# A change to a kernel

A Trainium2 kernel in raw Bass. Each change is traced through the code before it is run; then its result is given, and at the end why.

## The inputs

From the reference program:

~~~python
kernel_name = 'mk_gnn_preln_d4_gnn_r8_98f856'
~~~

The reference program's inputs, by name, type and shape:

~~~text
x: float32 [6250, 256]
src: int32 [100000]
dst: int32 [100000]
edge_type_11: int32 [100000]
L0_gnn_W_l: float32 [256, 256]
L0_gnn_W_r: float32 [256, 256]
L0_gnn_att: float32 [4, 64]
L0_gnn_bias: float32 [256]
L0_gnn_W1: float32 [256, 256]
L0_gnn_b1: float32 [256]
L0_gnn_W2: float32 [256, 256]
L0_gnn_b2: float32 [256]
L0_gnn_gamma1: float32 [256]
L0_gnn_beta1: float32 [256]
L0_gnn_gamma2: float32 [256]
L0_gnn_beta2: float32 [256]
L1_gnn_weight: float32 [256, 256]
L1_gnn_bias: float32 [256]
L1_gnn_alpha: float32 [11, 1]
L2_gnn_W1_msg: float32 [256, 256]
L2_gnn_b1_msg: float32 [256]
L2_gnn_W1_self: float32 [256, 256]
L2_gnn_b1_self: float32 [256]
L2_gnn_W2_msg: float32 [256, 256]
L2_gnn_b2_msg: float32 [256]
L2_gnn_W2_self: float32 [256, 256]
L2_gnn_b2_self: float32 [256]
L3_gnn_W_u: float32 [8, 256]
L3_gnn_b_u: float32 [8]
L3_gnn_W_v: float32 [8, 256]
~~~

## The kernel

This version passes the check below. Parts that the changes do not touch are left out, as marked.

~~~python
from contextlib import ExitStack
import numpy as np
import concourse.bass as bass
from concourse import mybir
F32 = mybir.dt.float32
I32 = mybir.dt.int32
BF16 = mybir.dt.bfloat16
ALU = mybir.AluOpType
ACT = mybir.ActivationFunctionType
AX = mybir.AxisListType
P = 128
N, D, E = (6250, 256, 100000)
NT = -(-N // P)
NP = NT * P
# ... lines 15 to 17 left out
PAIRS = ET // 2
NV = PAIRS + NT - 1
S = 2 * NV
SB = -(-S // P)
SP_ = SB * P
VP = SP_ // 2
VG = 4
NU = NV // VG
# ... lines 26 to 32 stand in the diff
RELS = 11
LN_EPS = BN_EPS = 1e-05
BIG = 1e+30
GT = 7
# ... lines 37 to 40 left out
class Count:
    def __init__(self, sem):
        self.sem, self.base = (sem, 0)
class U:
    def __init__(self, val, c):
        self.val, self.c = (val, c)
class Turn:
    def __init__(self, val, c, total, inside):
        self.val, self.c, self.total, self.inside = val, c, total, inside
    def has(self, lag):
        return self.inside or 0 <= self.c - lag < self.total
    def at(self, lag):
        return U(self.val - lag, self.c - lag)
def turns(eng, total, body, lag, steady=None, written_out=False):
# ... lines 55 to 70 left out
def build(nc, t, out):
    with ExitStack() as top:
        made = {}
        def own(name):
            made[name] = made.get(name, 0) + 1
            return name if made[name] == 1 else f'{name}_{made[name]}'
        def sb(name, shape, dt=F32, ctx=top):
            return ctx.enter_context(nc.sbuf_tensor(own(name), shape, dt))
        def bank(name, ctx):
            return ctx.enter_context(nc.psum_tensor(own(name), [P, 512], F32))
# ... lines 81 to 87 stand in the diff
        def part(region, at, shape):
            n = int(np.prod(shape))
            v = region[:, at:at + n]
            if len(shape) == 2:
                v = v.rearrange('p (a b) -> p a b', b=shape[1])
            elif len(shape) == 3:
                v = v.rearrange('p (a b c) -> p a b c', b=shape[1], c=shape[2])
            return v
        A256, B256, C256 = (tiles(A, D), tiles(B, D), tiles(C, D))
        ident = sb('ident', [P, P])
        iota = sb('iota', [P, P])
        gidx = sb('gidx', [P, ET], I32)
        rel = sb('rel', [P, S])
# ... lines 101 to 106 stand in the diff
        nmr = sb('nmr', [P, NT])
        deg = sb('deg', [P, NT])
# ... lines 109 to 111 left out
        def dram(name, shape, dt=F32):
            return nc.dram_tensor(name, shape, dt).ap()
        T0, T1, T2, T3 = (dram(f'table{i}', [NP, D]) for i in range(4))
# ... lines 115 to 119 left out
        et_d = dram('edge_tile_of_step', [P, SB])
        wgt_d = dram('weights_by_step', [P, S])
# ... lines 122 to 133 stand in the diff
        tr_full = [sem(f's_tr_full{b}') for b in (0, 1)]
        lhs_full = [sem(f's_lhs_full{b}') for b in (0, 1)]
        mid_full = [sem(f's_mid_full{b}') for b in (0, 1)]
# ... lines 137 to 143 stand in the diff
        slot_kept = [sem(f's_slot_kept{b}') for b in range(RING)]
        aux_full = [sem(f's_aux_full{b}') for b in (0, 1)]
        aux_free = [sem(f's_aux_free{b}') for b in (0, 1)]
        ping, pong, stats_done = (sem('s_ping'), sem('s_pong'), sem('s_stats'))
# ... lines 148 to 154 stand in the diff
        def of_visits(eng, table, v0, regs, top):
            eng.load(regs, table[0:1, bass.ds(v0, len(regs))])
            return [eng.snap(r, min_val=0, max_val=top) for r in regs]
        def registers(eng, name, n):
            name = own(f'r_{name}')
            return [eng.alloc_register(f'{name}_{k}') for k in range(n)]
        def at_tile(view, v):
            return view[:, bass.ds(v, 1), :].rearrange('p a c -> p (a c)')
# ... lines 163 to 173 left out
        with ExitStack() as ctx:
            pss = [bank(f'ps_m{i}', ctx) for i in range(2)]
            keys_i = part(A, 0, [ET]).bitcast(I32)
            keys = part(A, 800, [PAIRS])
# ... lines 178 to 197 left out
            with phase() as block:
# ... lines 199 to 249 left out
                def _(v):
# ... lines 251 to 268 left out
                    v.tensor_tensor(keys, keys, lane, ALU.add).then_inc(own_v, 1)
                    v.wait_ge(own_v, 1)
                    v.sem_inc(own_v, -1)
                    v.tensor_scalar(step_i, step_i, 1, None, ALU.logical_shift_right).then_inc(own_v, 1)
# ... lines 273 to 275 left out
                    v.wait_ge(own_v, 1)
# ... lines 277 to 282 stand in the diff
                        v.sem_inc(own_v, -1)
                    v.tensor_tensor(ntf, visit, pair, ALU.subtract)
                    v.tensor_scalar(pair, pair, float(PAIRS - 1), None, ALU.min).then_inc(own_v, 1)
# ... lines 286 to 305 left out
                    for c in range(SB):
# ... lines 307 to 311 left out
                        v.tensor_copy(visits[0:1, 1, c * 64:(c + 1) * 64], pss[1][0:1, 2 * P:3 * P].rearrange('p (k two) -> p k two', two=2)[:, :, 0]).then_inc(own_v, 1)
# ... lines 313 to 315 left out
                    v.tensor_scalar(visits[0:1, 4, :], visits[0:1, 1, :], 2 * RG0 - 1, None, ALU.bitwise_and)
# ... lines 317 to 323 stand in the diff
                    v.tensor_scalar(visits[0:1, 3, :], visits[0:1, 1, :], 1, None, ALU.logical_shift_right).then_inc(own_v, 1)
# ... lines 325 to 327 left out
                    v.wait_ge(hot_full[1], 1)
                    v.sem_inc(hot_full[1], -1)
# ... lines 330 to 367 left out
                def _(te):
# ... lines 369 to 387 left out
                        te.transpose(pss[0][:, 2 * P:3 * P], wrow[:, c, :], ident[:, :]).then_inc(tr_full[0], 1)
# ... lines 389 to 398 stand in the diff
                            v.bn_stats(st[:, bass.ds(u.val, 1), :].rearrange('p a c -> p (a c)'), at_tile(view, u.val))
# ... lines 400 to 431 left out
                    def _(a):
# ... lines 433 to 439 stand in the diff
                mb = sb('mid_bias', [P, 2], F32, ctx) if mid_bias else None
                hs = sb('src_tile', [P, 2, nsrc, D], F32, ctx)
                hT = sb('src_tile_T', [P, 2, 2 * nsrc, P], F32, ctx)
                uT = sb('mid_T', [P, 2, 2, P], F32, ctx) if mid_bias else None
                psT = [bank(f'psT{b}', ctx) for b in (0, 1)]
                psO = [bank(f'psO{b}', ctx) for b in (0, 1)]
                psM = [bank(f'psM{b}', ctx) for b in (0, 1)]
# ... lines 447 to 452 stand in the diff
                        sp.sem_inc(aux_full[0], 1)
                        sp.sem_inc(aux_full[1], 1)
                        if save:
                            for g in range(GT):
                                sp.wait_ge(s_add.sem, 2 + (g + 1) * GT + s_add.base)
                                for table, view in save:
                                    sp.dma_start(table[g * GT * P:(g + 1) * GT * P, :].rearrange('(t p) c -> p t c', p=P), view[:, g * GT:(g + 1) * GT, :]).then_inc(s_st.sem, 16)
                                    s_st.base += 16
                            sp.wait_ge(s_st.sem, s_st.base)
# ... lines 462 to 556 left out
                    def _(v):
# ... lines 558 to 579 left out
                        elif self_stages:
# ... lines 581 to 587 left out
                            for t_ in turns(v, NT, 8, 3):
# ... lines 589 to 594 left out
# ... lines 595 to 601 stand in the diff
                        def _(g):
                            gpsimd(g, rows)
                s_add.base += NT + 2
        def ln_pre(view, keep=None):
            def pre(a, u, hs):
# ... lines 607 to 615 left out
        def segment_softmax(LG, logits, heads, room, peak=None, beside=None, by_step=False):
# ... lines 617 to 628 left out
            with ExitStack() as ctx:
                carry = sb('carry', [P, SB, 3, H], F32, ctx)
                dstrow = sb('dstrow', [P, SB, P], F32, ctx)
                ps = [bank(f'ps_s{b}', ctx) for b in (0, 1)]
# ... lines 633 to 637 left out
                        def _(sp):
                            if h0 == 0:
                                load(sp, dstrow[:, :, :], dst_d.rearrange('p (c e) -> p c e', e=P))
                                if by_step:
                                    load(sp, valid, step_d.rearrange('p (c e) -> p c e', e=P))
                                    load(sp, etcol, et_d, allow_slow_non_contiguous=True)
                                loaded(sp)
                                sp.sem_inc(aux_full[0], 1)
# ... lines 646 to 874 left out
                        def _(a):
                            if beside:
                                beside(a)
                            for h in range(H):
                                a.wait_ge(ping, 1)
                                a.sem_inc(ping, -1)
                                x = a.activation(RL[:, h], RL[:, h], ACT.Exp)
                            x.then_inc(hot_full[0], 1)
# ... lines 883 to 886 left out
        def rows_count(name, n=2):
            return [Count(sem(f's_rows_{name}{b}')) for b in range(n)]
        def add_visits(v, u, regs, acc, ps, width, nbank):
            nt = of_visits(v, node_of, u.val * VG, regs, NT - 1)
            for j in range(VG):
                v.wait_ge(step_full, 1)
                v.sem_inc(step_full, -1)
                v.wait_ge(s_add.sem, u.val * VG + (j + nbank) + s_add.base)
                dst_ = at_tile(acc, nt[j])
                v.tensor_tensor(dst_, dst_, ps[(u.c * VG + j) % nbank][:, 0:width], ALU.add).then_inc(s_add.sem, 1)
        def zero_acc(v, acc_flat, nbank):
            v.memset(acc_flat, 0.0).then_inc(own_v, 1)
            v.wait_ge(own_v, 1)
            v.sem_inc(own_v, -1)
# ... lines 901 to 908 stand in the diff
                if keep:
                    keep(u, b)
# ... lines 911 to 917 stand in the diff
                sp.sem_inc(ring_free[b], 1)
            for b in range(ring):
                sp.sem_inc(ring_free[b], 1)
# ... lines 921 to 928 left out
        def gather(g, table, rows_of, s_rows, ring, per, free, idx):
# ... lines 930 to 934 left out
            def fetch(u):
                at = u.c % ring * wide
                for half in (0, 1):
# ... lines 938 to 940 left out
                    for j in range(per):
                        column = at + half * per + j
                        g.indirect_dma_start(out=rows_of(b * per + j), out_offset=None, in_=table, in_offset=bass.IndirectOffsetOnAxis(ap=idx[:, column:column + 1], axis=0)).then_inc(s_rows[b].sem, 16)
            for t_ in turns(g, steps, ring, 1):
# ... lines 945 to 947 left out
                if t_.has(0):
# ... lines 949 to 963 stand in the diff
                if own:
                    W = sb('own_weights', [P, 2, D], F32, ctx)
                    ownb = sb('own_bias', [P, D], F32, ctx)
                    h_tile = sb('own_tile', [P, D], F32, ctx)
                    hT = sb('own_T', [P, 2, P], F32, ctx)
                    psH = bank('ps_own_T', ctx)
                    psW = bank('ps_own', ctx)
                def beside(u):
                    return u.c % 2 == 0 and (not isinstance(u.val, int) or u.val // 2 < NT)
                with phase() as block:
                    @block.sync
                    def _(sp):
# ... lines 976 to 980 left out
                        if own:
                            load(sp, W[:, :, :], kchunks(t[own[1]]))
                            load(sp, ownb[:, :], bcast_row(t[own[2]]))
                        if weighted or fold or own:
# ... lines 985 to 991 stand in the diff
                            b = u.c // 2 % 2
                            if beside(u):
                                a.wait_ge(src_free[b], 1)
                                a.sem_inc(src_free[b], -1)
                                a.dma_start(parts[:, b, 0:CHAINS, :], scat.rearrange('(k n) c -> n k c', k=CHAINS)[bass.ds(u.val * (P // 2), P), :, :]).then_inc(s_load[b].sem, 16)
                        def own_fill(u):
                            if beside(u):
                                a.activation(h_tile[:, :], at_tile(own[0], u.val // 2), ACT.Copy).then_inc(mid_full[0], 1)
                        def own_copyT(u):
                            if beside(u):
                                a.wait_ge(tr_full[0], 1)
                                a.sem_inc(tr_full[0], -1)
                                a.activation(hT[:, :, :].rearrange('p k n -> p (k n)'), psH[:, 0:2 * P], ACT.Copy).then_inc(lhs_full[0], 1)
# ... lines 1005 to 1010 left out
                        if fold:
                            for t_ in turns(a, 2 * NT, 4, 0, written_out=True):
# ... lines 1013 to 1034 stand in the diff
                                te.sem_inc(mid_full[0], -1)
                                for k in (0, 1):
                                    x = te.transpose(psH[:, k * P:(k + 1) * P], h_tile[:, k * P:(k + 1) * P], ident[:, :])
                                x.then_inc(tr_full[0], 1)
                        def own_mm(u):
                            if beside(u):
# ... lines 1041 to 1055 stand in the diff
                                te.sem_inc(aux_full[1], -1)
                            for t_ in turns(te, NU, 2, 0, written_out=True):
                                multiply(t_.at(0))
# ... lines 1059 to 1068 stand in the diff
                        if fold:
                            s_add_start(v, NB)
# ... lines 1071 to 1077 stand in the diff
                            else:
                                for j in range(GS):
# ... lines 1080 to 1091 stand in the diff
                                v.wait_ge(s_load[b].sem, u.val // 4 * 16 + 16 + s_load[b].base)
                                v.tensor_reduce(total, parts[:, b].rearrange('p k c -> p c k'), AX.X, ALU.add).then_inc(own_v, 1)
                        def fold_add(u):
                            if beside(u):
# ... lines 1096 to 1102 stand in the diff
                                v.sem_inc(own_v, -1)
# ... lines 1104 to 1136 stand in the diff
            if fold:
                for b in (0, 1):
                    s_load[b].base += 16 * len(range(b, NT, 2))
        def attention_fetch0(LG, attc, room):
            G = part(room, 0, [RG0 * EG, D])
            rows_by = part(room, RG0 * EG * D, [2, GS * P // 2]).bitcast(BF16)
            spread = part(room, RG0 * EG * D + GS * P, [2, GS * P])
            s_rows = rows_count('att0_', RG0)
# ... lines 1145 to 1147 left out
            with ExitStack() as ctx:
                idx = sb('gather_rows', [P, 2 * RG0 * EG], I32, ctx)
# ... lines 1150 to 1154 left out
                with phase() as block:
                    @block.sync
                    def _(sp):
                        sp.wait_ge(ping, 1)
                        sp.sem_inc(ping, -1)
                        for h in range(HEADS0):
                            load(sp, attc[h % 2 * 64:h % 2 * 64 + 64, h // 2, h:h + 1], t['L0_gnn_att'][h:h + 1, :].rearrange('a c -> c a'), allow_slow_non_contiguous=True)
                        loaded(sp)
                        sp.sem_inc(pong, 1)
                        def keep(u, b):
# ... lines 1165 to 1171 stand in the diff
                    @block.scalar
                    def _(a):
                        def rows_in(u):
# ... lines 1175 to 1191 left out
                    def _(te):
                        regs = registers(te, 'nt_att0', VG)
                        def fetch_xr(u):
# ... lines 1195 to 1198 left out
                            nt = te.snap(regs[u.c % VG], min_val=0, max_val=NT - 1)
# ... lines 1200 to 1238 left out
                    def _(v):
# ... lines 1240 to 1251 left out
                        def hots(u):
                            if u.c % VG:
                                return
                            b = u.c // VG % 2
                            v.wait_ge(s_row_in[b], 16)
                            v.sem_inc(s_row_in[b], -16)
                            v.tensor_scalar(spread[:, b, :], rows_by[:, b, :], lane_no[:, 0:1], None, ALU.is_equal).then_inc(hot_ready[b], 1)
# ... lines 1259 to 1295 left out
                        for b in (0, 1):
                            v.wait_ge(aux_free[b], 1)
                            v.sem_inc(aux_free[b], -1)
                            v.wait_ge(row_free[b], 1)
# ... lines 1300 to 1314 stand in the diff
                with phase() as block:
                    @block.sync
                    def _(sp):
                        pairs = registers(sp, f'pair_in_{name}', VG)
                        def back(u):
                            b = u.c % LB
                            pair = of_visits(sp, pair_of, u.val * VG, pairs, PAIRS - 1)
                            sp.wait_ge(back_free[b], 1)
# ... lines 1323 to 1350 left out
                    def _(te):
                        def multiply(u):
# ... lines 1353 to 1357 left out
                            for j in range(VG):
# ... lines 1359 to 1365 left out
                                x.then_inc(step_full, 1)
# ... lines 1367 to 1369 left out
                    def _(v):
                        regs = registers(v, f'nt_{name}', VG)
# ... lines 1372 to 1377 stand in the diff
                        for b in (0, 1):
                            v.sem_inc(slot_kept[b], 1)
                        zero_acc(v, acc_flat, NB)
                        def scale(u):
                            b, lb = (u.c % 2, u.c % LB)
                            pair = of_visits(v, pair_of, u.val * VG, pairs, PAIRS - 1)
                            v.wait_ge(s_back_in[lb], 16 * VG)
                            v.sem_inc(s_back_in[lb], -16 * VG)
# ... lines 1386 to 1412 left out
        def grp(view, u, n=GT):
            return view[:, bass.ds(u.val * n, n), :]
        def column_norm(Y, gamma, beta, finish, scale_, gb, beside=None):
# ... lines 1416 to 1423 left out
                    def _(sp):
                        load(sp, gb[:, 0, :], bcast_row(gamma))
                        load(sp, gb[:, 1, :], bcast_row(beta))
                        if beside:
                            beside(sp)
                        sp.wait_ge(s_in.sem, s_in.base)
                        sp.sem_inc(aux_full[0], 1)
                    @block.gpsimd
                    def _(g):
                        g.memset(ones[:, 0, :], 1.0).then_inc(own_p, 1)
                        g.wait_ge(own_p, 1)
                        g.sem_inc(own_p, -1)
                        g.affine_select(out=ones[:, 1, :], in_=ones[:, 0, :], compare_op=ALU.is_ge, fill=0.0, base=TAIL - 1, pattern=[[0, P]], channel_multiplier=-1).then_inc(own_p, 1)
                        g.wait_ge(own_p, 1)
                        g.sem_inc(own_p, -1)
                        g.sem_inc(hot_full[0], 1)
# ... lines 1440 to 1535 left out
        def scatter_pass(SUP, room, table):
            Q = 4
            NQ = S // Q
            RB = 4
# ... lines 1540 to 1553 left out
                earlier = sb('earlier', [P, 2, Q], F32, ctx)
                idx = sb('idx', [P, RB, Q], I32, ctx)
# ... lines 1556 to 1767 left out
                    def _(g):
                        gather(g, T4, lambda k: G[:, k, :], s_rows, R3, GS, free3, idx)
                    @block.scalar
                    def _(a):
                        def rows_in(u):
                            b = u.c % 2
                            a.wait_ge(row_free[b], 1)
                            a.sem_inc(row_free[b], -1)
                            a.dma_start(rows_by[:, b, :], rrow_d[bass.ds(u.val * GS, GS), :].rearrange('(a q) e -> a (q e)', a=1).partition_broadcast(P).rearrange('p a e -> p (a e)')).then_inc(s_row_in[b], 16)
                        for t_ in turns(a, NU, 2, 0, written_out=True):
                            rows_in(t_.at(0))
# ... lines 1779 to 1802 left out
                        def hots(u):
                            b = u.c % 2
                            v.wait_ge(s_row_in[b], 16)
                            v.sem_inc(s_row_in[b], -16)
                            v.tensor_scalar(spread[:, b, :], rows_by[:, b, :], lane_no[:, 0:1], None, ALU.is_equal).then_inc(hot_full[b], 1)
# ... lines 1808 to 1889 left out
        with ExitStack() as L0:
            LG = sb('logits0', [P, SP_, HEADS0], F32, L0)
            attc = sb('att_cols', [P, 2, HEADS0], F32, L0)
# ... lines 1893 to 1901 stand in the diff
                with phase() as block:
                    @block.sync
                    def _(sp):
                        def group(u):
                            sp.wait_ge(src_free[0], 1)
                            sp.sem_inc(src_free[0], -1)
                            sp.dma_start(xl[:, :, :], T0[bass.ds(u.val * (GT * P), GT * P), :].rearrange('(t p) c -> p t c', p=P)).then_inc(s_load[0].sem, 16)
                        for t_ in turns(sp, GT, GT, 0):
                            group(t_.at(0))
                        sp.wait_ge(s_zero.sem, s_zero.base)
# ... lines 1912 to 1923 left out
                    def _(v):
                        v.sem_inc(src_free[0], 1)
# ... lines 1926 to 1931 stand in the diff
                            v.tensor_scalar(x2[:, :, 0:1], hit, -1.0, BIG, ALU.add, ALU.mult).then_inc(own_v, 1)
# ... lines 1933 to 2019 left out
        dense_loop(1, D, w_ffn, copy_pre, post_ffn, mid_bias=True, nrows=1, prepare=(norm_mult, norm_shift))
# ... lines 2021 to 2034 left out
        def post_support(v, u, ps, rows):
# ... lines 2036 to 2043 stand in the diff
                def norm(u):
                    x = a.activation(at_tile(A256, u.val), at_tile(B256, u.val), ACT.Relu, bias=nmr[:, bass.ds(u.val, 1)], scale=rstd[:, bass.ds(u.val, 1)])
                    if u.c % GT == GT - 1:
                        x.then_inc(res_full[0], 1)
                for t_ in turns(a, NT, GT, 0):
                    norm(t_.at(0))
            @block.sync
            def _(sp):
                for g in range(GT):
                    sp.wait_ge(res_full[0], 1)
                    sp.sem_inc(res_full[0], -1)
# ... lines 2055 to 2063 stand in the diff
                load(sp, rows[:, 0, :], bcast_row(t[f'L2_gnn_b{k}_msg']))
# ... lines 2065 to 2076 stand in the diff
            v.scalar_tensor_tensor(out=y, in0=rows[:, 0, :], scalar=dg, in1=y, op0=ALU.mult, op1=ALU.add).then_inc(own_v, 1)
# ... lines 2078 to 2095 stand in the diff
            LG3 = sb('logits3', [P, SP_, HEADS3], F32, L3)
            SV = sb('dst_scores', [P, NT, HEADS3], F32, L3)
# ... lines 2098 to 2104 left out
            def post_uv(v, u, ps, rows):
                v.tensor_tensor(H4[:, bass.ds(u.val, 1), D:WT].rearrange('p a c -> p (a c)'), ps[:, 0:HEADS3], rows[:, 0, 0:HEADS3], ALU.add)
                return v.tensor_copy(at_tile(SV, u.val), ps[:, HEADS3:2 * HEADS3])
            dense_loop(1, 2 * HEADS3, w_uv, pre_uv, post_uv, nrows=1, save=[(T4, H4)])
# ... lines 2109 to 2115 stand in the diff
                    @block.vector
                    def _(v):
                        def final(u):
                            acc = ACC3[:, bass.ds(u.val * GT, GT), :]
                            v.tensor_scalar(rd[:, :, :], acc[:, :, D:WT], 0.5, None, ALU.max).then_inc(own_v, 1)
# ... lines 2121 to 2175 left out
~~~

## The check

Each version is built for the chip and then run in the instruction-level simulator with its race detector on. The run must end, and the outputs must be finite and agree with the reference within bounds. A version can fail by a data race, a semaphore race, a deadlock, NaN or inf, wrong values, a read of memory that it has not written, or a refusal by the build. The simulator fills memory that was never written with NaN and refuses most reads of bytes that still belong to an earlier tile.

## Change 1, to the kernel above

~~~diff
--- before.py
+++ after.py
@@ -26,7 +26,7 @@
 GS = 2 * VG
 EG = 4
 NEG = ET // EG
-RG, RG0 = (6, 8)
+RG, RG0 = (12, 8)
 EROWS = ET - (SB - 1) * P
 HEADS0, HEADS3 = (4, 8)
 WT = D + HEADS3
@@ -81,7 +81,7 @@
         def sem(name):
             return top.enter_context(nc.semaphore(name))
         A = sb('regionA', [P, NT * 264])
-        B = sb('regionB', [P, NT * 265])
+        B = sb('regionB', [P, NT * 266])
         C = sb('regionC', [P, NT * 264])
         def tiles(region, width, cols=None):
             return region[:, 0:NT * width].rearrange('p (t c) -> p t c', c=width)
@@ -101,6 +101,7 @@
         visits = sb('visits', [1, 5, VP], I32)
         node_of, pair_of, slot_of, group_of, slot0_of = (visits[0:1, k, :] for k in range(5))
         visits_by = sb('visits_by_group', [1, NEG], I32)
+        units_by = sb('units_by_group', [1, NEG], I32)
         lane_no = sb('lane_no', [P, 1])
         eps = sb('eps', [P, 1])
         rstd = sb('rstd', [P, NT])
@@ -122,12 +123,14 @@
         srccol_d = dram('sources_by_step', [P, S])
         Eb = dram('edge_rows', [PAIRS, P, 2 * D])
         scat = dram('scatter_sums', [CHAINS * ND, D])
+        x_d = dram('x_kept', [NP, D])
         s_in = Count(sem('s_in'))
         s_meta = sem('s_meta')
         s_tiles = sem('s_tiles')
         s_st = Count(sem('s_st'))
         s_back = Count(sem('s_back'))
         s_zero = Count(sem('s_zero'))
+        s_x = [sem(f's_x{g}') for g in range(GT)]
         own_v, own_a, own_p = (sem(f's_own_{k}') for k in 'vap')
         src_full = [sem(f's_src_full{b}') for b in (0, 1)]
         src_free = [sem(f's_src_free{b}') for b in (0, 1)]
@@ -137,7 +140,7 @@
         act_full = [sem(f's_act_full{b}') for b in (0, 1)]
         res_full = [sem(f's_res_full{b}') for b in (0, 1)]
         res_free = [sem(f's_res_free{b}') for b in (0, 1)]
-        hot_full = [sem(f's_hot_full{b}') for b in (0, 1)]
+        hot_full = [sem(f's_hot_full{b}') for b in range(4)]
         hot_free = [sem(f's_hot_free{b}') for b in (0, 1)]
         idx_full = [sem(f's_idx_full{b}') for b in range(RING)]
         slot_free = [sem(f's_slot_free{b}') for b in range(RING)]
@@ -148,7 +151,8 @@
         step_full = sem('s_step_full')
         s_landed = Count(sem('s_landed'))
         s_used = Count(sem('s_used'))
-        ring_free = [sem(f's_ring_free{b}') for b in range(RG0)]
+        s_units = Count(sem('s_units'))
+        ring_free = [sem(f's_ring_free{b}') for b in range(RG)]
         hot_ready = [sem(f's_hot_ready{b}') for b in (0, 1)]
         s_add = Count(sem('s_add'))
         s_load = [Count(sem(f's_load{b}')) for b in (0, 1)]
@@ -277,6 +281,10 @@
                     v.sem_inc(own_v, -1)
                     v.scalar_tensor_tensor(out=odd, in0=visit, scalar=-2.0, in1=stepno, op0=ALU.mult, op1=ALU.add)
                     v.tensor_scalar(visits_by[0:1, :], keys[0:1, :].rearrange('p (g two) -> p g two', two=2)[:, :, 1], 1.0, None, ALU.add)
+                    v.tensor_scalar(units_by[0:1, :], keys[0:1, :].rearrange('p (g two) -> p g two', two=2)[:, :, 1], float(VG), None, ALU.add).then_inc(own_v, 1)
+                    v.wait_ge(own_v, 1)
+                    v.sem_inc(own_v, -1)
+                    v.tensor_scalar(units_by[0:1, :], units_by[0:1, :], 2, None, ALU.logical_shift_right)
                     for c in range(SB):
                         v.tensor_scalar(below, keys, visit[:, c:c + 1], 0.0, ALU.is_lt, ALU.add, accum_out=pair[:, c:c + 1]).then_inc(own_v, 1)
                         v.wait_ge(own_v, 1)
@@ -317,7 +325,7 @@
                     v.tensor_scalar(visits[0:1, 2, :], visits[0:1, 1, :], 171.0, None, ALU.mult).then_inc(own_v, 1)
                     v.wait_ge(own_v, 1)
                     v.sem_inc(own_v, -1)
-                    v.tensor_scalar(visits[0:1, 2, :], visits[0:1, 2, :], 11, None, ALU.logical_shift_right).then_inc(own_v, 1)
+                    v.tensor_scalar(visits[0:1, 2, :], visits[0:1, 2, :], 12, None, ALU.logical_shift_right).then_inc(own_v, 1)
                     v.wait_ge(own_v, 1)
                     v.sem_inc(own_v, -1)
                     v.scalar_tensor_tensor(out=visits[0:1, 2, :], in0=visits[0:1, 2, :], scalar=float(-2 * RG), in1=visits[0:1, 1, :], op0=ALU.mult, op1=ALU.add)
@@ -389,10 +397,14 @@
                     te.wait_ge(res_free[0], 1)
                     te.sem_inc(res_free[0], -1)
             s_in.base = base_in + 32
-        def ln_stats(view):
+        def ln_stats(view, beside=None):
             with ExitStack() as ctx:
                 st = sb('ln_parts', [P, NT, 6], F32, ctx)
                 with phase() as block:
+                    if beside:
+                        @block.sync
+                        def _(sp):
+                            beside(sp)
                     @block.vector
                     def _(v):
                         def stats(u):
@@ -433,7 +445,7 @@
                         a.wait_ge(ping, 1)
                         a.sem_inc(ping, -1)
                         a.activation(rstd[:, :], rstd[:, :], ACT.Sqrt, bias=eps[:, 0:1]).then_inc(pong, 1)
-        def dense_loop(nsrc, ncols, wload, pre, post, mid_bias=False, nrows=0, save=None, beside=None, self_stages=(), gpsimd=None, prepare=None):
+        def dense_loop(nsrc, ncols, wload, pre, post, mid_bias=False, nrows=0, save=None, beside=None, self_stages=(), gpsimd=None, prepare=None, first_in=None):
             with ExitStack() as ctx:
                 W = sb('weights', [P, max(2 * nsrc, 4 if mid_bias else 2), ncols], F32, ctx)
                 rows = sb('bias_rows', [P, nrows, D], F32, ctx) if nrows else None
@@ -447,6 +459,8 @@
                 with phase() as block:
                     @block.sync
                     def _(sp):
+                        if first_in:
+                            first_in(sp)
                         wload(sp, W, rows, mb)
                         sp.wait_ge(s_in.sem, s_in.base)
                         sp.sem_inc(src_full[0], 1)
@@ -595,7 +609,7 @@
                                 if t_.has(3):
                                     logit(t_.at(3))
                         else:
-                            for t_ in turns(v, NT, 8, 0):
+                            for t_ in turns(v, NT, 8, 0, written_out=first_in is not None):
                                 use(t_.at(0))
                     if gpsimd:
                         @block.gpsimd
@@ -901,8 +915,7 @@
             s_add_start(v, nbank)
         def s_add_start(v, nbank):
             v.sem_inc(s_add.sem, nbank)
-        def landed_groups(sp, s_rows, used, unused, ring, keep=None, kept=None):
-            behind = ring // 2
+        def landed_groups(sp, s_rows, used, unused, ring, behind, by, top, keep=None, kept=None):
             def group(u):
                 b = u.c % ring
                 sp.wait_ge(s_rows[b].sem, (u.val - b) // ring * (16 * EG) + 16 * EG + s_rows[b].base)
@@ -911,7 +924,7 @@
                 sp.sem_inc(s_landed.sem, 1)
             def release(u):
                 b = u.c % ring
-                done = sp.value_load(visits_by[0:1, bass.ds(u.val, 1)], min_val=1, max_val=NV)
+                done = sp.value_load(by[0:1, bass.ds(u.val, 1)], min_val=1, max_val=top)
                 if kept:
                     kept(u, b)
                 sp.wait_ge(used.sem, done + (used.base + unused))
@@ -949,15 +962,17 @@
                     bring(t_.at(0))
                 if t_.has(1):
                     fetch(t_.at(1))
-        def plain_pass(name, table, acc, acc_flat, width, weighted, fold=None, own=None):
-            NB = 4
-            s_rows = rows_count(name, RG)
+        plain_rows = rows_count('plain', RG)
+        def plain_pass(name, table, room, acc, acc_flat, weighted, fold=None, own=None):
+            NB, HB, LATE = (12, 4, 3)
+            s_rows = plain_rows
             with ExitStack() as ctx:
-                G = sb('rows_in', [P, RG * EG, width], F32, ctx)
+                G = part(room, 0, [RG * EG, D])
                 idx = sb('gather_rows', [P, 2 * RG * EG], I32, ctx)
-                hot = sb('hot', [P, 2, GS, P], F32, ctx)
+                hot = sb('hot', [P, HB, GS, P], F32, ctx)
                 wgt = sb('step_weights', [P, S], F32, ctx) if weighted else None
-                ps = [bank(f'ps_p{i}', ctx) for i in range(NB)]
+                banks = [bank(f'ps_p{i}', ctx) for i in range(NB // 2)]
+                ps = [banks[i // 2][:, i % 2 * D:(i % 2 + 1) * D] for i in range(NB)]
                 if fold:
                     parts = part(fold[1], 0, [2, CHAINS + 1, D])
                     total = part(fold[1], 2 * (CHAINS + 1) * D, [D])
@@ -985,7 +1000,7 @@
                             loaded(sp)
                             sp.sem_inc(aux_full[0], 1)
                             sp.sem_inc(aux_full[1], 1)
-                        landed_groups(sp, s_rows, s_add, NB, RG)
+                        landed_groups(sp, s_rows, s_units, 0, RG, RG - 2, units_by, NU)
                     @block.scalar
                     def _(a):
                         def sums_in(u):
@@ -1013,22 +1028,22 @@
                                 sums_in(t_.at(0))
                     @block.gpsimd
                     def _(g):
-                        gather(g, table, lambda k: G[:, k, 0:D], s_rows, RG, EG, ring_free, idx)
+                        gather(g, table, lambda k: G[:, k, :], s_rows, RG, EG, ring_free, idx)
                     @block.tensor
                     def _(te):
-                        slots, groups = registers(te, f'slot_{name}', VG), registers(te, f'group_{name}', VG)
+                        slots, groups = registers(te, f'slot_{name}', VG), registers(te, f'group_{name}', 1)
                         def multiply(u):
-                            b = u.c % 2
+                            b = u.c % HB
                             slot = of_visits(te, slot_of, u.val * VG, slots, 2 * RG - 1)
-                            group = of_visits(te, group_of, u.val * VG, groups, NEG)
+                            last_group, = of_visits(te, group_of, u.val * VG + (VG - 1), groups, NEG)
                             te.wait_ge(hot_full[b], 1)
                             te.sem_inc(hot_full[b], -1)
+                            te.wait_ge(s_add.sem, (u.val + 1) * VG + s_add.base)
+                            te.wait_ge(s_landed.sem, (last_group & 255) + s_landed.base)
                             for j in range(VG):
-                                te.wait_ge(s_landed.sem, (group[j] & 255) + s_landed.base)
-                                te.wait_ge(s_add.sem, u.val * VG + (j + 1) + s_add.base)
                                 for k in (0, 1):
-                                    x = te.matmul(ps[(u.c * VG + j) % NB][:, 0:width], hot[:, b, 2 * j + k, :], at_tile(G, slot[j] * 2 + k), start=k == 0, stop=k == 1)
-                                x.then_inc(step_full, 1)
+                                    x = te.matmul(ps[(u.c * VG + j) % NB], hot[:, b, 2 * j + k, :], at_tile(G, slot[j] * 2 + k), start=k == 0, stop=k == 1)
+                            x.then_inc(s_units.sem, 1)
                         def own_trans(u):
                             if beside(u):
                                 te.wait_ge(mid_full[0], 1)
@@ -1041,15 +1056,17 @@
                                 te.wait_ge(lhs_full[0], 1)
                                 te.sem_inc(lhs_full[0], -1)
                                 for k in (0, 1):
-                                    x = te.matmul(psW[:, 0:D], hT[:, k, :], W[:, k, :], start=k == 0, stop=k == 1)
+                                    x = te.matmul(psW[:, u.c // 2 % 2 * D:(u.c // 2 % 2 + 1) * D], hT[:, k, :], W[:, k, :], start=k == 0, stop=k == 1)
                                 x.then_inc(res_full[0], 1)
                         if own:
                             te.wait_ge(aux_full[1], 1)
                             te.sem_inc(aux_full[1], -1)
-                            for t_ in turns(te, NU, 2, 0, steady=2 * (NT - 1), written_out=True):
-                                own_trans(t_.at(0))
-                                multiply(t_.at(0))
-                                own_mm(t_.at(0))
+                            for t_ in turns(te, NU, 4, 1, steady=2 * (NT - 1), written_out=True):
+                                if t_.has(0):
+                                    own_trans(t_.at(0))
+                                    multiply(t_.at(0))
+                                if t_.has(1):
+                                    own_mm(t_.at(1))
                         else:
                             if weighted:
                                 te.wait_ge(aux_full[1], 1)
@@ -1059,10 +1076,6 @@
                     @block.vector
                     def _(v):
                         regs = registers(v, f'nt_{name}', VG)
-                        if width > D:
-                            v.memset(G[:, :, D:width], 1.0).then_inc(own_v, 1)
-                            v.wait_ge(own_v, 1)
-                            v.sem_inc(own_v, -1)
                         if weighted or fold or own:
                             v.wait_ge(aux_full[0], 1)
                             v.sem_inc(aux_full[0], -1)
@@ -1071,7 +1084,7 @@
                         else:
                             zero_acc(v, acc_flat, NB)
                         def hots(u):
-                            b = u.c % 2
+                            b = u.c % HB
                             if weighted:
                                 for j in range(GS):
                                     x = weighted_one_hot(v, hot[:, b, j, :], u.val * GS + j, wgt)
@@ -1080,12 +1093,17 @@
                                     x = one_hot(v, hot[:, b, j, :], u.val * GS + j)
                             x.then_inc(hot_full[b], 1)
                         def adds(u):
-                            add_visits(v, u, regs, acc, ps, width, NB)
+                            nt = of_visits(v, node_of, u.val * VG, regs, NT - 1)
+                            v.wait_ge(s_units.sem, u.val + 1 + s_units.base)
+                            for j in range(VG):
+                                v.wait_ge(s_add.sem, u.val * VG + (j + NB) + s_add.base)
+                                x = at_tile(acc, nt[j])
+                                v.tensor_tensor(x, x, ps[(u.c * VG + j) % NB], ALU.add).then_inc(s_add.sem, 1)
                         def own_out(u):
                             if beside(u):
                                 v.wait_ge(res_full[0], 1)
                                 v.sem_inc(res_full[0], -1)
-                                v.tensor_tensor(at_tile(own[0], u.val // 2), psW[:, 0:D], ownb[:, :], ALU.add)
+                                v.tensor_tensor(at_tile(own[0], u.val // 2), psW[:, u.c // 2 % 2 * D:(u.c // 2 % 2 + 1) * D], ownb[:, :], ALU.add)
                         def fold_sum(u):
                             b = u.c // 2 % 2
                             if beside(u):
@@ -1096,7 +1114,7 @@
                                 v.wait_ge(own_v, 1)
                                 v.sem_inc(own_v, -1)
                                 v.sem_inc(src_free[u.c // 2 % 2], 1)
-                                v.wait_ge(s_add.sem, u.val * VG + NB + s_add.base)
+                                v.wait_ge(s_add.sem, max(0, u.val + 1 - LATE) * VG + NB + s_add.base)
                                 x = at_tile(acc, u.val // 2)
                                 v.tensor_tensor(x, x, total, ALU.add).then_inc(own_v, 1)
                                 v.wait_ge(own_v, 1)
@@ -1104,33 +1122,28 @@
                         if fold:
                             for b in (0, 1):
                                 v.sem_inc(src_free[b], 1)
-                            for t_ in turns(v, NU, 4, 1, steady=2 * (NT - 1), written_out=True):
+                            for t_ in turns(v, NU, 4, LATE, steady=2 * (NT - 1), written_out=True):
                                 if t_.has(0):
                                     hots(t_.at(0))
                                 if t_.has(0):
                                     fold_sum(t_.at(0))
-                                if t_.has(1):
-                                    adds(t_.at(1))
+                                if t_.has(LATE):
+                                    adds(t_.at(LATE))
                                 if t_.has(0):
                                     fold_add(t_.at(0))
                             for b in (0, 1):
                                 v.wait_ge(src_free[b], 1)
                                 v.sem_inc(src_free[b], -1)
                         elif own:
-                            for t_ in turns(v, NU, 2, 1, steady=2 * (NT - 1), written_out=True):
+                            for t_ in turns(v, NU, 4, LATE + 1, steady=2 * (NT - 1), written_out=True):
                                 if t_.has(0):
                                     hots(t_.at(0))
-                                if t_.has(1):
-                                    adds(t_.at(1))
-                                if t_.has(1):
-                                    own_out(t_.at(1))
-                        else:
-                            for t_ in turns(v, NU, 2, 1, written_out=True):
-                                if t_.has(0):
-                                    hots(t_.at(0))
-                                if t_.has(1):
-                                    adds(t_.at(1))
+                                if t_.has(LATE):
+                                    adds(t_.at(LATE))
+                                if t_.has(LATE + 1):
+                                    own_out(t_.at(LATE + 1))
             s_add.base += NV + NB
+            s_units.base += NU
             s_landed.base += NEG
             for b in range(RG):
                 s_rows[b].base += 16 * EG * len(range(b, NEG, RG))
@@ -1165,7 +1178,7 @@
                             sp.dma_start(Eb[bass.ds(u.val * 2, 2), :, :].rearrange('a p c -> p a c'), G[:, b * EG:(b + 1) * EG, :].rearrange('p (a k) c -> p a (k c)', k=2)).then_inc(s_keep[b].sem, 16)
                         def kept(u, b):
                             sp.wait_ge(s_keep[b].sem, (u.val - b) // RG0 * 16 + 16 + s_keep[b].base)
-                        landed_groups(sp, s_rows, s_used, 0, RG0, keep, kept)
+                        landed_groups(sp, s_rows, s_used, 0, RG0, RG0 // 2, visits_by, NV, keep, kept)
                     @block.gpsimd
                     def _(g):
                         gather(g, T0, lambda k: G[:, k, :], s_rows, RG0, EG, ring_free, idx)
@@ -1300,15 +1313,15 @@
                             v.sem_inc(row_free[b], -1)
             s_landed.base += NEG
             s_used.base += NV
-        def attention_sum(name, LG, heads, head_major, extras, acc, acc_flat, room):
+        LB = 3
+        s_back_in = [sem(f's_back_in{b}') for b in range(LB)]
+        back_free = [sem(f's_back_free{b}') for b in range(LB)]
+        def attention_sum(name, LG, heads, head_major, extras, count, acc, acc_flat, room):
             NB = 4
-            width = D + heads + sum((k for _, k in extras))
-            LB = 3
+            width = D + heads + sum((k for _, k in extras)) + count
             GL = part(room, 0, [LB, VG, 2 * D])
             Gs = part(room, LB * GS * D, [2 * GS, width])
             hot = part(room, LB * GS * D + 2 * GS * width, [2, GS, P])
-            s_back_in = [sem(f's_back_in_{name}{b}') for b in range(LB)]
-            back_free = [sem(f's_back_free_{name}{b}') for b in range(LB)]
             with ExitStack() as ctx:
                 minus = sb('minus_rel', [P, S], F32, ctx)
                 ps = [bank(f'ps_p{i}', ctx) for i in range(NB)]
@@ -1372,6 +1385,10 @@
                         pairs = registers(v, f'pair_{name}', VG)
                         for b in range(LB):
                             v.sem_inc(back_free[b], 1)
+                        if count:
+                            v.memset(Gs[:, :, width - 1:width], 1.0).then_inc(own_v, 1)
+                            v.wait_ge(own_v, 1)
+                            v.sem_inc(own_v, -1)
                         v.tensor_scalar(minus[:, :], rel[:, :], -1.0, None, ALU.mult).then_inc(own_v, 1)
                         v.wait_ge(own_v, 1)
                         v.sem_inc(own_v, -1)
@@ -1893,9 +1910,9 @@
             attention_fetch0(LG, attc, B)
             PK = sb('peaks_last', [P, SP_, HEADS0 + 1], F32, L0)
             segment_softmax(LG, LG[:, :, :], HEADS0, (A, B), peak=PK, by_step=True, beside=lambda a: zero_sums(a, range(3, CHAINS)))
-            WB = D + 2 * HEADS0 + 1
+            WB = D + 2 * HEADS0 + 2
             ACCB = tiles(B, WB)
-            attention_sum('a0', LG, HEADS0, True, [(PK, HEADS0 + 1)], ACCB, B[:, 0:NT * WB], A)
+            attention_sum('a0', LG, HEADS0, True, [(PK, HEADS0 + 1)], 1, ACCB, B[:, 0:NT * WB], A)
             with ExitStack() as ctx:
                 xl = part(A, 0, [GT, D])
                 sm = [sb(f'small{k}', [P, GT, HEADS0], F32, ctx) for k in range(4)]
@@ -1926,6 +1943,7 @@
                         def join(u):
                             acc = ACCB[:, bass.ds(u.val * GT, GT), :]
                             wsum, peak, hit = (acc[:, :, D:D + 4], acc[:, :, D + 4:D + 8], acc[:, :, D + 8:D + 9])
+                            v.tensor_copy(deg[:, bass.ds(u.val * GT, GT)], acc[:, :, D + 9])
                             e, s_, x2, x3 = (k[:, :, :] for k in sm)
                             sl = SL[:, bass.ds(u.val * GT, GT), :]
                             bw = [P, GT, HEADS0]
@@ -2036,8 +2054,15 @@
             return v.tensor_copy(at_tile(A256, u.val), ps[:, 0:D])
         dense_loop(1, D, w_one('L1_gnn_weight'), ln_pre(B256), post_support)
         scatter_pass(A256, C, T1)
-        plain_pass('l1', T1, B256, None, D, True, fold=(t['L1_gnn_bias'], A))
-        ln_stats(B256)
+        plain_pass('l1', T1, C, B256, None, True, fold=(t['L1_gnn_bias'], A))
+        def put_away(sp):
+            for g in range(GT):
+                sp.dma_start(x_d[g * GT * P:(g + 1) * GT * P, :].rearrange('(t p) c -> p t c', p=P), B256[:, g * GT:(g + 1) * GT, :]).then_inc(s_st.sem, 16)
+                s_st.base += 16
+        def bring_back(sp):
+            for g in range(GT):
+                sp.dma_start(B256[:, g * GT:(g + 1) * GT, :], x_d[g * GT * P:(g + 1) * GT * P, :].rearrange('(t p) c -> p t c', p=P)).then_inc(s_x[g], 16)
+        ln_stats(B256, put_away)
         with phase() as block:
             @block.scalar
             def _(a):
@@ -2055,9 +2080,7 @@
                     sp.dma_start(T2[g * GT * P:(g + 1) * GT * P, :].rearrange('(t p) c -> p t c', p=P), A256[:, g * GT:(g + 1) * GT, :]).then_inc(s_st.sem, 16)
                     s_st.base += 16
                 sp.wait_ge(s_st.sem, s_st.base)
-        WC = D + 1
-        ACC1 = tiles(C, WC)
-        plain_pass('l2a', T2, ACC1, C[:, 0:NT * WC], WC, False, own=(A256, 'L2_gnn_W1_self', 'L2_gnn_b1_self'))
+        plain_pass('l2a', T2, B, C256, C[:, 0:NT * D], False, own=(A256, 'L2_gnn_W1_self', 'L2_gnn_b1_self'))
         def conv_weights(k):
             def w(sp, W, rows, mb):
                 load(sp, W[:, 0:2, :], kchunks(t[f'L2_gnn_W{k}_msg']))
@@ -2065,12 +2088,11 @@
             return w
         def sums_pre(acc):
             def pre(a, u, hs):
-                return a.activation(hs[:, 0, :], acc[:, bass.ds(u.val, 1), 0:D].rearrange('p a c -> p (a c)'), ACT.Copy)
+                return a.activation(hs[:, 0, :], at_tile(acc, u.val), ACT.Copy)
             return pre
         def post_conv1(v, u, ps, rows):
             y = at_tile(A256, u.val)
-            dg = ACC1[:, bass.ds(u.val, 1), D:D + 1].rearrange('p a c -> p (a c)')
-            v.tensor_copy(deg[:, bass.ds(u.val, 1)], dg)
+            dg = deg[:, bass.ds(u.val, 1)]
             v.tensor_tensor(y, y, ps[:, 0:D], ALU.add).then_inc(own_v, 1)
             v.wait_ge(own_v, 1)
             v.sem_inc(own_v, -1)
@@ -2078,18 +2100,20 @@
             v.wait_ge(own_v, 1)
             v.sem_inc(own_v, -1)
             return v.scalar_tensor_tensor(out=y, in0=y, scalar=0.1, in1=y, op0=ALU.mult, op1=ALU.max)
-        dense_loop(1, D, conv_weights(1), sums_pre(ACC1), post_conv1, nrows=1, save=[(T3, A256)])
-        plain_pass('l2b', T3, C256, C[:, 0:NT * D], D, False, own=(A256, 'L2_gnn_W2_self', 'L2_gnn_b2_self'))
+        dense_loop(1, D, conv_weights(1), sums_pre(C256), post_conv1, nrows=1, save=[(T3, A256)])
+        plain_pass('l2b', T3, B, C256, C[:, 0:NT * D], False, own=(A256, 'L2_gnn_W2_self', 'L2_gnn_b2_self'))
         def post_conv2(v, u, ps, rows):
-            x = at_tile(B256, u.val)
-            v.tensor_tensor(x, x, at_tile(A256, u.val), ALU.add).then_inc(own_v, 1)
+            x, y = at_tile(B256, u.val), at_tile(A256, u.val)
+            v.scalar_tensor_tensor(out=y, in0=rows[:, 0, :], scalar=deg[:, bass.ds(u.val, 1)], in1=y, op0=ALU.mult, op1=ALU.add).then_inc(own_v, 1)
             v.wait_ge(own_v, 1)
             v.sem_inc(own_v, -1)
-            v.scalar_tensor_tensor(out=x, in0=rows[:, 0, :], scalar=deg[:, bass.ds(u.val, 1)], in1=x, op0=ALU.mult, op1=ALU.add).then_inc(own_v, 1)
+            v.tensor_tensor(y, y, ps[:, 0:D], ALU.add).then_inc(own_v, 1)
             v.wait_ge(own_v, 1)
             v.sem_inc(own_v, -1)
-            return v.tensor_tensor(x, x, ps[:, 0:D], ALU.add)
-        dense_loop(1, D, conv_weights(2), sums_pre(C256), post_conv2, nrows=1)
+            if u.val % GT == 0:
+                v.wait_ge(s_x[u.val // GT], 16)
+            return v.tensor_tensor(x, x, y, ALU.add)
+        dense_loop(1, D, conv_weights(2), sums_pre(C256), post_conv2, nrows=1, first_in=bring_back)
         ln_stats(B256)
         H4 = tiles(A, WT)
         with ExitStack() as L3:
@@ -2109,7 +2133,7 @@
             attention_fetch3(LG3, SV, C, A)
             segment_softmax(LG3, LG3[:, :, :], HEADS3, (A, C))
             ACC3 = tiles(C, WT)
-            attention_sum('a3', LG3, HEADS3, False, [], ACC3, C[:, 0:NT * WT], A)
+            attention_sum('a3', LG3, HEADS3, False, [], 0, ACC3, C[:, 0:NT * WT], A)
             with ExitStack() as ctx:
                 rd = sb('denominators', [P, GT, HEADS3], F32, ctx)
                 with phase() as block:
~~~

### Trace

1. Diff in order.
 - RG 6→12; B widened to 266 columns per tile; `units_by` and DRAM `x_d` added.
 - Seven `s_x`, four `hot_full`, `s_units`, twelve `ring_free`; `units_by` computed; slot shift 11→12.
 - `ln_stats` gains `beside`; `dense_loop` gains `first_in` and a written-out vector loop.
 - `landed_groups` takes `behind`, `by`, `top`.
 - `plain_pass`: G moves into a room, 4 hot buffers, 12 half-bank accumulators, adds 3 units late, own result 4 late, `psW` in two halves.
 - `attention_sum`: `s_back_in`/`back_free` shared; ones column added.
 - `deg` taken in `join`; x kept in DRAM across layer 2; `post_conv2` reordered.

2. Sizes. ET is on a left-out line. 100000 edges in tiles of 128 need at least 782. NV//VG comes out exact with ET=784, which gives PAIRS 392, NV 440, NU 110, NEG 196; these values are used below. G takes 48·256=12288 columns of B (13034) or C (12936). In region A the attention layout takes 6144+16·266+2048=12448 of 12936. All fit. The l1 and l2 passes lose a 24 KiB tile and gain 8 KiB of hot buffers. Other growth is about 1 KiB, and its total cannot be formed from the printed lines.

3. Is the slot number right? It is pair − 24·((pair·171)>>12). 23·171=3933 gives 0, 24·171=4104 gives 1, 383·171=65493 gives 15, 384·171=65664 gives 16, 391·171=66861 gives 16. Exact throughout.

4. `units_by` = (key+4)>>2 = key//4+1: key 0 gives 1, key 439 gives 110=NU. The add increments `own_v`, the wait and decrement follow, then the shift. Before it, `v.sem_inc(own_v, -1)` has left the count at 0. Its reader on sync comes phases later.

5. Can the gather ring stall? sp at trip t waits for group t, then releases t−10. Group 12 needs slot 0, released at trip 10. The release waits for the unit holding the last visit of group t−10; that unit reaches at most three pairs on, about group t−8, already announced. No cycle appears in the printed lines. The `gather` interior and RING are left out, so the index semaphores for ring 12 cannot be checked.

6. Accumulators. `s_add_start` gives 12. Unit 0 uses banks 0,1, unit 1 uses 2,3, unit 2 uses 4,5, and unit 3 returns to 0,1. Its wait is `(u.val + 1) * VG` = 16 = 12 + the four adds of unit 0. The vector engine waits for `s_units` ≥ u+1, the end of all eight matmuls of the unit. So no add meets a matmul in one bank. A second half's `start` clears only bits over the bank, as the Trainium skill says under PSUM, and the first half is finished by then.

7. Hot buffers. `hots(4)` rewrites buffer 0 at turn 4. `adds(0)` at turn 3 waited `s_units` ≥ 1, so the matmuls of unit 0 are done and `hot_full[0]` is consumed. Closed by that wait.

8. The fold. `fold_add(u)` waits `max(0, u.val + 1 - LATE) * VG + NB`: turn 0 asks 12 and gets 12, turn 3 asks 16 after `adds(0)`. A middle turn 50 asks 48·4+12, reached by `adds(47)` just before. The last folded turn 96 is alike.

9. The own path on the PE side. At turn t the order is `own_trans(t)`, `multiply(t)`, `own_mm(t-1)`, with work at even units. hT: the copy for unit 2 waits for the transposes of turn 2, issued after `own_mm(0)` of turn 1; matmuls complete in program order. psH: `own_mm(0)` waited for the copy out of it. Both hold.

10. `psW`: is `own_out(u)` ordered before `own_mm(u+2)`? Unit 0 is written to columns 0–255 at PE turn 1; unit 2 to columns 256–511 at PE turn 3, in the same 2 KiB bank `ps_own`. On the vector engine, `adds(0)` is at turn 3 and `own_out(0)` at turn 4, after `hots(4)` and `adds(1)`. `own_mm(2)` stands behind `multiply(3)`, which asks `hot_full[3]` (turn 3), `s_add` ≥ 16 (reached by `adds(0)`, turn 3) and landed groups. Its own wait is `lhs_full[0]`, which comes from the scalar copy of psH. None of these comes after `own_out(0)`.

11. The reverse direction: `own_out(0)` waits `res_full[0]` ≥ 1, met by `own_mm(0)`; `adds(1)` waits `s_units` ≥ 2. Neither waits for `own_mm(2)`. So a PE write and a VectorE read of one bank, same quadrants, are unordered. A middle trip, unit 50: `own_mm(52)` at turn 53 needs no add later than `adds(50)`, while `own_out(50)` follows `adds(51)`. The pattern repeats up to 94/96. Same-half reuse is ordered: `own_mm(4)` sits behind `multiply(5)`, which needs `adds(2)`, after `own_out(0)`. The skill's PSUM page says that disjoint columns of one bank still collide, and asks for guarding by bank × quadrant.

12. Did the old code have this? There `own_mm(2)` followed `multiply(2)`, whose wait for the last visit needed adds through unit 1; `own_out(0)` preceded `adds(1)`. It was ordered, and the new lag loses that order. `res_full` may now reach 2, but its increments come in PE order, so each wait has one meaning.

13. `back_free` is now shared by a0 and a3. Each call starts with one increment per buffer. Whether a0 drains them at its end lies in left-out lines; otherwise a3 could overrun GL. Open.

14. x. `put_away` stores B256 and adds 7·16 to `s_st.base`; the next phase's sp waits the full total before B becomes G. `bring_back` starts after l2b's phase; `post_conv2` waits `s_x[u.val // GT]` ≥ 16 at tiles 0,7,…,42 before touching x. Each semaphore is used once.

15. `deg`: width is 256+4+5+1=266, so the ones column is 265=D+9, as `join` reads it. The memset has its `own_v` wait. Whether left-out lines reuse `deg` is unseen.

16. Weighing: every value and count checked holds; the fault found is the unordered same-bank pair on `ps_own` in l2a, repeated in l2b. The forecast is a PSUM bank conflict reported as a data race, the doubt being whether the detector works by bank or only by bytes.

Verdict before the run: it fails with a data race (chance of passing: 39 in 100).

### Result

The version failed with a data race.

~~~text
PsumBankConflict: PSUM bank conflict (core 0): PE WRITE(ps_own) and the earlier DVE READ(ps_own) both use PSUM bank 7, partitions 0-31, and nothing orders them: the earlier instruction is DVE instruction #7608 and engine PE is only synchronized with DVE instructions through #7595.
Prior Instruction I-69343 : DVE TensorTensor out=[dt.float32@regionA_set:[[12936, 128], [1, 256]]] in=[dt.float32@ps_own_set:[[512, 128], [1, 256]], dt.float32@own_bias_set:[[256, 128], [1, 256]]] op=AluOpType.add 
Current Instruction I-59079 :  PE Matmult out=[dt.float32@ps_own_set+256:[[512, 128], [1, 256]]] in=[dt.float32@own_weights_set:[[512, 128], [1, 256]], dt.float32@own_T_set:[[256, 128], [1, 128]]] start_tensor_calc=True stop_tensor_calc=False tile_size=(128, 128) tile_position=(0, 0) 
~~~

## Trying a fix

Steps 10 and 11 found this fault. DVE #7608 is `own_out` reading half 0 of `ps_own`; the PE write at +256 is `own_mm` two units later. Between #7595 and #7608 lie eight `hots`, four `adds` and `own_out`, so #7595 ends `adds` of the same unit.

~~~diff
--- before.py
+++ after.py
@@ -1136,11 +1136,11 @@
                                 v.sem_inc(src_free[b], -1)
                         elif own:
-                            for t_ in turns(v, NU, 4, LATE + 1, steady=2 * (NT - 1), written_out=True):
+                            for t_ in turns(v, NU, 4, LATE, steady=2 * (NT - 1), written_out=True):
                                 if t_.has(0):
                                     hots(t_.at(0))
                                 if t_.has(LATE):
+                                    own_out(t_.at(LATE))
+                                if t_.has(LATE):
                                     adds(t_.at(LATE))
-                                if t_.has(LATE + 1):
-                                    own_out(t_.at(LATE + 1))
             s_add.base += NV + NB
             s_units.base += NU
~~~

`own_mm(u + 2)` follows `multiply(u + 3)`, whose `s_add` wait needs the last add of unit u. With `own_out(u)` before that add, the read is ordered. `own_out(u)` needs `own_mm(u)`, behind `multiply(u + 1)`, which needs only `adds(u - 2)`: no cycle, and no new space. The same lines serve l2a and l2b. The remaining risk is a later fault that this one hid, such as `back_free` in a3 or the `s_x` reload. Chance of passing: 77 in 100.

The patched version passed the check.

The pass confirms the new order; the patched version was not run on a chip. It cures the fault. Of change 1 it takes back only the fourth unit of lag of `own_out`, and for an even unit `adds(u)` now stands behind the `res_full` wait. In the forecast, "needs only `adds(u - 2)`" is false: `multiply(u + 1)` also waits for `hot_full` and `s_landed`. The count of eight `hots` rests on `one_hot`, a left-out line, so the reading of #7595 is likely.

## Why change 1 failed

Deciding rule, from the message and the Trainium skill's PSUM page: a TensorE write and a VectorE read of one bank and quadrant must be ordered, disjoint columns included. Before the change, `own_out(u)` followed `adds(u)` in one turn, ahead of `adds(u + 1)`, and `own_mm(u + 2)` waited for the latter through `multiply(u + 2)`. On a chip an overlap raises `PSUM_COLLISION` and can return wrong data; this kernel on a chip was not run.

The trace in hindsight. Steps 10, 11 and 12 decided it.

False in step 8: "turn 3 asks 16". `beside` needs an even `u.c`, so `fold_add(3)` does nothing; the next active turn after 2 is 4, asking 2·4+12 = 20, reached by `adds(1)` in that turn. Step 16's "every value and count checked holds" is false for the same reason.

Step 2 assumed ET; steps 5, 13 and 15 left doubts on unprinted lines (ring indices, `back_free` draining, `deg` reuse). The patched version keeps that code, so the simulator accepts it. The message settles step 16's doubt: the detector goes by bank.

To carry over. When a software-pipelined loop's lags change or a PSUM tile is split into halves of one bank, check that accesses by different engines to the same bank and quadrant are still ordered, by a wait on the earlier access itself or on a later compute instruction or drain of its engine, or through a chain of such waits, since disjoint columns do not separate engines.
